# A change to a kernel

A Trainium2 kernel in raw Bass for eight cores. Each change is traced through the code before it is run; then its result is given, and at the end why.

## The inputs

From the reference program:

~~~python
kernel_name = 'mk_seq_preln_d2_jaxref_1024_8b3606'
~~~

The reference program's inputs, by name, type and shape, before any split over the cores:

~~~text
L0_attn_x: float32 [8, 2048, 1024]
L0_attn_Wq: float32 [1024, 1024]
L0_attn_bq: float32 [1024]
L0_attn_Wk: float32 [1024, 1024]
L0_attn_bk: float32 [1024]
L0_attn_Wv: float32 [1024, 1024]
L0_attn_bv: float32 [1024]
L0_attn_Wo: float32 [1024, 1024]
L0_attn_bo: float32 [1024]
L0_attn_decay_params: float32 [16, 2]
L0_attn_mix_weights: float32 [16, 2]
L0_ffn_weight: float32 [1024, 1024]
L0_ffn_bias: float32 [1024]
L1_attn_Wq: float32 [1024, 1024]
L1_attn_bq: float32 [1024]
L1_attn_Wk: float32 [1024, 1024]
L1_attn_bk: float32 [1024]
L1_attn_Wv: float32 [1024, 1024]
L1_attn_bv: float32 [1024]
L1_attn_Wo: float32 [1024, 1024]
L1_attn_bo: float32 [1024]
L1_attn_ln_gamma: float32 [1024]
L1_attn_ln_beta: float32 [1024]
L1_ffn_w_gate: float32 [2816, 1024]
L1_ffn_w_up: float32 [2816, 1024]
L1_ffn_w_down: float32 [1024, 2816]
~~~

## The kernel

This version passes the check below. Parts that the changes do not touch are left out, as marked.

~~~python
import numpy as np
import ml_dtypes
from contextlib import ExitStack
import concourse.bass as bass
import concourse.mybir as mybir
from concourse.bass_utils import run_bass_kernel_spmd
F32 = mybir.dt.float32
BF16 = mybir.dt.bfloat16
F16 = mybir.dt.float16
AF = mybir.ActivationFunctionType
ALU = mybir.AluOpType
AX = mybir.AxisListType
BFNP = ml_dtypes.bfloat16
T = 2048
D = 1024
NT = T // 128
NC = D // 128
NH = 16
NHP = 8
LNEPS = 1e-5
NI = 22
I_DIM = 2816
SB_LOW, SB_END = 16512, 229344
ND = 11
DN_AT = SB_END - (NI * D + 2 * NC * I_DIM) * 2
WG_AT = DN_AT + ND * D * 2
DN2_AT = WG_AT + NC * I_DIM * 2
WU_AT = DN2_AT + (NI - ND) * D * 2
class Space:
    def __init__(self, nc, prefix, at):
        self.nc, self.prefix, self.at = nc, prefix, at
    def __call__(self, name, shape, dtype):
        size = int(np.prod(shape[1:])) * mybir.dt.size(dtype)
        t = self.nc.alloc_sbuf_tensor_at(self.prefix + name, shape, dtype, offset=self.at)
        self.at += (size + 31) // 32 * 32
        assert self.at <= SB_END, (self.prefix + name, self.at)
        return t
class Tally:
    def __init__(self, nc, name):
        self.sem = nc.alloc_semaphore(name)
        self.n = 0
    def up(self):
        self.n += 1
        return 1
class Common:
    def __init__(self, nc):
        sp = Space(nc, "c_", SB_LOW)
# ... lines 48 to 66 stand in the diff
        self.w_loaded = nc.alloc_semaphore("ffn_weights_in")
        self.w_turned = nc.alloc_semaphore("ffn_weights_turned")
def layer_norm_stats(v, x, lst, c, bn, mean_var):
    for i in range(2):
        v.bn_stats(lst[:, c + 6 * i:c + 6 * i + 6], x[:, i * 512:(i + 1) * 512]).then_inc(bn.sem, bn.up())
# ... lines 72 to 76 left out
def block_scales(v, dv, xg, bm, nblk, qmax, eps):
    v.wait_ge(dv.sem, dv.n)
    v.tensor_reduce(bm[:, 0:nblk].unsqueeze(2), xg, AX.X, ALU.max,
                    apply_absolute_value=True).then_inc(dv.sem, dv.up())
# ... lines 81 to 88 left out
def quant_fp6(v, dv, x_ap, out_ap, scr, nblk, done, blk=32):
    W = nblk * blk
    bm, q = scr["bm"], scr["q8"]
# ... lines 92 to 102 left out
    v.tensor_tensor(qg, xg, rb, ALU.mult, saturate=False).then_inc(dv.sem, dv.up())
# ... lines 104 to 107 left out
class Prep:
    def __init__(self, nc, nm, at, jobs, slab, quant, blk):
        sb = Space(nc, nm, at)
        self.units = [(w, s, c, s0, ww) for w, s, nch, width, ww in jobs
                      for c in range(nch) for s0 in range(0, width, ww)]
# ... lines 113 to 115 left out
        self.scr["bm"] = sb("bm", [128, 3 * slab // blk], F32)
# ... lines 117 to 120 left out
        self.stored = [nc.alloc_semaphore(f"{nm}stored{i}") for i in range(2)]
    def load(self, sp, i):
        w, s, c, s0, ww = self.units[i]
        if i >= 2:
            sp.wait_ge(self.quantised, i - 1)
        sp.dma_start(out=self.wch[i % 2][:, 0:ww],
                     in_=w.ap()[c * 128:(c + 1) * 128, s0:s0 + ww]).then_inc(self.loaded[i % 2], 16)
    def sync_units(self, sp, a, b):
        if a == 0:
            self.load(sp, 0)
        for i in range(a, min(b, len(self.units))):
            if i + 1 < len(self.units):
                self.load(sp, i + 1)
            w, s, c, s0, ww = self.units[i]
            sp.wait_ge(self.quantised, i + 1)
            sp.dma_start(out=s.ap()[c * 128:(c + 1) * 128, s0:s0 + ww],
                         in_=self.wqb[i % 2][:, 0:ww]).then_inc(self.stored[i % 2], 16)
# ... lines 138 to 147 left out
    def sync_end(self, sp):
        n = len(self.units)
        sp.wait_ge(self.stored[0], 16 * ((n + 1) // 2))
        sp.wait_ge(self.stored[1], 16 * (n // 2))
class Prep4:
    def __init__(self, nc, nm, at, jobs):
        sb = Space(nc, nm, at)
        self.units = [(w, s, c, s0, ww) for w, s, nch, width, ww in jobs
                      for c in range(nch) for s0 in range(0, width, ww)]
# ... lines 157 to 159 left out
        self.bm = [sb(f"bm{i}", [128, 192], F32) for i in range(2)]
# ... lines 161 to 163 left out
        self.stored = [nc.alloc_semaphore(f"{nm}stored{i}") for i in range(4)]
        self.step = [nc.alloc_semaphore(f"{nm}lane_steps{i}") for i in range(2)]
        self.quantised = nc.alloc_semaphore(nm + "quantised")
    def load(self, sp, i):
        w, s, c, s0, ww = self.units[i]
        if i >= 4:
            sp.wait_ge(self.quantised, i - 3)
        sp.dma_start(out=self.wch[i % 4][:, 0:ww],
                     in_=w.ap()[c * 128:(c + 1) * 128, s0:s0 + ww]).then_inc(self.loaded[i % 4], 16)
    def sync_units(self, sp, turn, nturn, first):
        n = len(self.units)
        for i in range(3):
            self.load(sp, i)
        for i in range(n):
            if i + 3 < n:
                self.load(sp, i + 3)
            w, s, c, s0, ww = self.units[i]
            sp.wait_ge(self.quantised, i + 1)
            sp.dma_start(out=s.ap()[c * 128:(c + 1) * 128, s0:s0 + ww],
                         in_=self.wqb[i % 4][:, 0:ww]).then_inc(self.stored[i % 4], 16)
# ... lines 184 to 190 stand in the diff
            sp.wait_ge(self.stored[b], 16 * len(range(b, len(self.units), 4)))
    def lane(self, v, lane):
        for u in range(lane, len(self.units), 2):
            ww = self.units[u][4]
            nb, k, sem = ww // 16, 7 * (u // 2), self.step[lane]
            y, q, mag, bm, x = self.y[lane], self.q[lane], self.mag[lane], self.bm[lane], self.wch[u % 4]
# ... lines 197 to 201 left out
            v.tensor_reduce(bm[:, 0:nb].unsqueeze(2), xg, AX.X, ALU.max, apply_absolute_value=True).then_inc(sem, 1)
# ... lines 203 to 237 left out
def advance(steps, n):
    for _ in range(n):
        next(steps, None)
def build_fused():
    nc = bass.Bass("TRN2", target_bir_lowering=False)
    x0 = nc.dram_tensor("x", [T, D], F32, kind="ExternalInput")
    y = nc.dram_tensor("y", [T, D], F32, kind="ExternalOutput")
    x2 = nc.dram_tensor("xs2", [T, D], F32, kind="Internal")
    x3 = nc.dram_tensor("xs3", [T, D], F32, kind="Internal")
    def attn_dram(layer, pre):
# ... lines 248 to 254 stand in the diff
            d["gtab"] = nc.dram_tensor(pre + "gtab", [NH, NG], F16, kind="Internal")
        else:
# ... lines 257 to 259 left out
    dA = attn_dram(0, "a0_")
    f0_w = nc.dram_tensor("f0_w", [D, D], F32, kind="ExternalInput")
    f0_b = nc.dram_tensor("f0_b_row", [1, D], F32, kind="ExternalInput")
    f0_stg = nc.dram_tensor("f0_stg", [D, D], BF16, kind="Internal")
    dC = attn_dram(1, "a1_")
    f1_wg = nc.dram_tensor("f1_wg", [I_DIM, D], F32, kind="ExternalInput")
    f1_wu = nc.dram_tensor("f1_wu", [I_DIM, D], F32, kind="ExternalInput")
    f1_wd = nc.dram_tensor("f1_wd", [D, I_DIM], F32, kind="ExternalInput")
    stg_g = nc.dram_tensor("f1_stg_g", [I_DIM, D], BF16, kind="Internal")
    stg_u = nc.dram_tensor("f1_stg_u", [I_DIM, D], BF16, kind="Internal")
    stg_d = nc.dram_tensor("f1_stg_dn", [D, I_DIM], BF16, kind="Internal")
    cm = Common(nc)
    prep = Prep(nc, "p0_", cm.wo_at, [(f0_w, f0_stg, NC, D, D)], D, quant_fp6, 32)
    heads(nc, dv, "a0_", 0, cm, dA, x0, prep)
    rows0(nc, cm, dA, dC, x0, x2, f0_stg, f0_b)
    prep = Prep4(nc, "p1_", SB_END - 42 * 1024, [(f1_wd, stg_d, NC, I_DIM, 704), (f1_wg, stg_g, NI, D, D),
# ... lines 276 to 284 left out
def heads(nc, dv, pre, layer, cm, dram, x_d, prep):
    ctx = ExitStack()
    sb = Space(nc, pre, cm.rest)
    def ps(name, shape, dtype=F32):
        return ctx.enter_context(nc.psum_tensor(pre + name, shape, dtype))
    def sem(name):
        return nc.alloc_semaphore(pre + name)
# ... lines 292 to 313 stand in the diff
    psS = [ps("psS0", [128, 1024]), ps("psS1", [128, 1024])]
    pA, pB, pj = [ps("pA0", [128, 512]), ps("pA1", [128, 512])], ps("pB", [128, 512]), ps("pj", [128, 512])
    ptr = [pA[0].bitcast(BF16), pB.bitcast(BF16)]
    def pqk(i):
        return pA[1] if i < 8 and i % 2 else pj
    c_in = sem("consts_in")
# ... lines 320 to 328 stand in the diff
        vp, ve = sem("v_projected"), sem("v_copied")
        mk = sem("masked")
        dm_in, dist_in = sem("decays_in"), sem("dist_in")
        mix_v, mix_a = sem("mix_vector"), sem("mix_scalar")
# ... lines 333 to 344 stand in the diff
            if hp < 2 and layer == 1:
                continue
            if hp >= 2:
                g.wait_ge(qk, 8 * (hp - 1))
            for j, src in enumerate((dram["wqT"], dram["wkT"])):
# ... lines 350 to 359 stand in the diff
        for h2 in range(2):
            h = 2 * hp + h2
            sp.dma_start(out=emask[hp % 2][:, h2 * 4096:h2 * 4096 + 3968],
                         in_=bass.AP(dram["gtab"], h * NG, [[1, 128], [1, 3968]])).then_inc(em_in[hp % 2], 16)
    def sync_heads(sp):
        def load_x(t):
            if t >= 4:
                sp.wait_ge(u_s, t - 3)
            sp.dma_start(out=xt[t % 4], in_=x_d.ap()[t * 128:(t + 1) * 128, :]).then_inc(x_in[t % 4], 16)
        if layer == 0:
            load_x(0)
            sp.dma_start(out=eye[:], in_=cm.eye_d.ap()).then_inc(eye_in, 16)
# ... lines 372 to 381 stand in the diff
            sp.wait_ge(g_v, 4)
            sp.dma_start(out=dram["gtab"].ap(), in_=gtab).then_inc(tab_out, 16)
# ... lines 384 to 389 stand in the diff
                sp.dma_start(out=cm.wdT[1][:, n * D:(n + 1) * D], in_=prep.units[0][1].ap()[:, c * 128:(c + 1) * 128],
                             transpose=True).then_inc(cm.w_loaded, 16)
            prep.sync_units(sp, turn, NI - ND, 4 * NC)
            prep.sync_end(sp)
    def vector_heads(v):
# ... lines 395 to 407 left out
        def table(k):
            cw = min(1024, NG - 1024 * k)
            v.wait_ge(g_a, 2 * k + 2)
            v.tensor_tensor(gtab[:, 1024 * k:1024 * k + cw], gtmp[0][:, 0:cw], gtmp[1][:, 0:cw], ALU.add).then_inc(g_v, 1)
        def stats(t):
            v.wait_ge(x_in[t % 4], 16 * (t // 4 + 1))
            if t >= 2:
                v.wait_ge(u_s, t - 1)
            layer_norm_stats(v, xt[t % 4], lst, (t % 2) * 16, cm.bn, mv_s)
        def normalise(t):
            c0 = (t % 2) * 16
            v.wait_ge(rstd_s, t + 1)
            if t >= 2:
# ... lines 421 to 431 stand in the diff
            units = prep.vector_units(v, dv, 0, len(prep.units))
            stats(0)
            for t in range(NT):
# ... lines 435 to 458 stand in the diff
            if hp >= 2:
                v.wait_ge(sc, 64 * (hp - 1))
            v.tensor_scalar(qkb[j][hp % 2][:, ts * 512:(ts + 1) * 512], pqk(i)[:],
                            (bq, bk)[j][:, hp:hp + 1], None, ALU.add).then_inc(qe, 1)
        if layer == 0:
            for g in range(NSTEP):
                hp, qb, kc = g // 64, g // 16 % 4, g % 16
                if g % 64 == 0:
                    v.wait_ge(em_in[hp % 2], 32 * (hp // 2 + 1))
                c0 = (T - 1) + qb * 512 - kc * 128
                m3 = msk[g % NM][:].rearrange("p (h w) -> p h w", h=2)
                p3 = psS[g % 2][:].rearrange("p (h w) -> p h w", h=2)
                em = emask[hp % 2][:]
# ... lines 472 to 474 left out
                    v.wait_ge(ex, g - NM + 1)
                v.tensor_tensor(m3, p3, e3, ALU.mult).then_inc(mk, 1)
# ... lines 477 to 483 stand in the diff
            for h in range(64):
                advance(units, 2)
                if h % 2 == 0 and h >= 2:
                    weigh(h // 2 - 1)
                advance(units, 8)
                if h < 56:
                    qk_copy(8 + h)
            for _ in units:
                pass
        weigh(31)
    def scalar_heads(s):
# ... lines 495 to 501 left out
        def u_copy(t):
            s.wait_ge(tr, t + 1)
            s.activation(out=u_fm[:].rearrange("p (c w) -> p c w", c=NC)[:, :, t * 128:(t + 1) * 128],
                         in_=ptr[t % 2][:].rearrange("p (c w) -> p c w", c=NC), func=AF.Identity,
                         bias=np.float32(0.0)).then_inc(cp, 1)
        def qk_copy(i):
            hp, (j, ts) = i // 8, GROUPS[i % 8]
            s.wait_ge(qk, i + 1)
            if hp >= 2:
                s.wait_ge(sc, 64 * (hp - 1))
            s.activation(out=qkb[j][hp % 2][:, ts * 512:(ts + 1) * 512], in_=pqk(i)[:], func=AF.Identity,
                         bias=(bq, bk)[j][:, hp:hp + 1]).then_inc(qe, 1)
        def table(k):
            cw = min(1024, NG - 1024 * k)
            if k == 0:
                s.wait_ge(dist_in, 16)
            else:
                s.wait_ge(g_v, k)
# ... lines 520 to 532 stand in the diff
                    s.activation(out=dm[:, 2:4], in_=dm[:, 2:4], func=AF.Exp).then_inc(mix_a, 1)
                if t == 6:
                    s.wait_ge(mix_v, 6)
                    s.activation(out=dm[:, 2:4], in_=dm[:, 2:4], func=AF.Ln).then_inc(mix_a, 1)
# ... lines 537 to 543 stand in the diff
        def recip(b):
            s.wait_ge(pvd, 16 * (b + 1))
            s.activation(out=lsum[:], in_=pB[:], func=AF.Ln).then_inc(lnd, 1)
            s.wait_ge(lnd, b + 1)
            if b:
                s.wait_ge(at, b)
            s.activation(out=rec[:], in_=lsum[:], func=AF.Exp, scale=np.float32(-1.0)).then_inc(rc, 1)
        for g in range(NSTEP):
            if g >= NE:
                s.wait_ge(pvd, g - NE + 1)
            if layer == 0:
                s.wait_ge(mk, g + 1)
# ... lines 556 to 565 left out
    def tensor_heads(pe):
        def transposes(t):
            if t == 0:
                pe.wait_ge(eye_in, 16)
            pe.wait_ge(u_s, t + 1)
            if t >= 2:
                pe.wait_ge(cp, t - 1)
            for c in range(NC):
                inst = pe.transpose(ptr[t % 2][:, c * 128:(c + 1) * 128], ubf[t % 2][:, c * 128:(c + 1) * 128], eye[:])
            inst.then_inc(tr, 1)
        def v_project(t):
            if t == 0:
                pe.wait_ge(wv_in, 16)
            pe.wait_ge(cp, t + 1)
            if t >= 2:
                pe.wait_ge(ve, t - 1)
            for half in range(2):
                for c in range(NC):
                    inst = pe.matmul(psS[t % 2][:, half * 512:(half + 1) * 512],
                                     u_fm[:, c * T + t * 128:c * T + (t + 1) * 128],
                                     wv[:, c * D + half * 512:c * D + half * 512 + 512], start=(c == 0), stop=(c == NC - 1))
            inst.then_inc(vp, 1)
        def qk_project(i, c):
            hp, (j, ts) = i // 8, GROUPS[i % 8]
            if c == 0:
                if i % 8 == 0:
                    pe.wait_ge(w_in[hp % 2], 32 * (layer * NHP // 2 + hp // 2 + 1))
# ... lines 593 to 596 left out
            w0, u = j * D + c * 128, u_fm[:, c * T + ts * 512:c * T + (ts + 1) * 512]
            pe.matmul(pqk(i)[0:64, :], wqk[hp % 2][:, w0:w0 + 64], u, start=(c == 0), stop=(c == NC - 1),
                      tile_position=(0, 0))
            inst = pe.matmul(pqk(i)[64:128, :], wqk[hp % 2][:, w0 + 64:w0 + 128], u, start=(c == 0), stop=(c == NC - 1),
                             tile_position=(0, 64))
# ... lines 602 to 612 stand in the diff
            for c in range(NC):
                qk_project(i, c)
        scores_read = mk if layer == 0 else ex
        q_need = {0: 2, 4: 3, 8: 4, 12: 5, 16: 6, 32: 7, 48: 8}
        def scores(g):
            hp, qb, kc = g // 64, g // 16 % 4, g % 16
            qsl, ksl = slice(qb * 512, (qb + 1) * 512), slice(kc * 128, (kc + 1) * 128)
            q, k = qkb[0][hp % 2], qkb[1][hp % 2]
            if g % 64 in q_need:
                pe.wait_ge(qe, 8 * hp + q_need[g % 64])
# ... lines 623 to 627 left out
        def weighted(g):
            hp, b, kc = g // 64, g // 16, g % 16
            vb = kc * D + hp * 128
            e, first, last = ebf[g % NE], kc == 0, kc == NT - 1
# ... lines 632 to 657 left out
def rows0(nc, cm, dA, dC, x_d, y_d, stg, fb_d):
    ctx = ExitStack()
    sb = Space(nc, "r0_", cm.rest)
    def ps(name, shape, dtype=F32):
        return ctx.enter_context(nc.psum_tensor("r0_" + name, shape, dtype))
# ... lines 663 to 671 stand in the diff
    u32 = sb("u32", [128, D], F32)
    q8, bm = sb("q8", [128, D], FP8), sb("bm", [128, 3 * 32], F32)
    xqb, xqT = [sb(f"xqb{i}", [128, D], BF16) for i in range(2)], [sb(f"xqT{i}", [128, D], BF16) for i in range(2)]
    ub = [sb(f"ub{i}", [128, D], BF16) for i in range(3)]
# ... lines 676 to 683 stand in the diff
    fm, fa, mvb, rsb, ubs = sem("ffn"), sem("ffn_added"), sem("mean_var1"), sem("rstd1"), sem("u1")
    tu, cu, vm, vc = sem("u1_transposed"), sem("u1_copied"), sem("v_projected"), sem("v_copied")
    small = Tally(nc, "r0_scalar_steps")
    def sync_r0(sp):
        def load(t):
# ... lines 689 to 700 stand in the diff
                sp.wait_ge(ubs, t)
            sp.dma_start(out=y_d.ap()[t * 128:(t + 1) * 128, :], in_=xt[t % 4][:]).then_inc(st[t % 4], 16)
            if t + 3 < NT:
                load(t + 3)
# ... lines 705 to 713 stand in the diff
            for j, src in enumerate((dC["wqT"], dC["wkT"])):
# ... lines 715 to 720 stand in the diff
            q3 = q8[:].rearrange("p (n i) -> p n i", i=32)
            v.wait_ge(ua, t + 1)
            if t:
# ... lines 724 to 730 stand in the diff
            v.tensor_tensor(q3, u3, bm[:, 64:96].unsqueeze(2).broadcast_to([128, 32, 32]), ALU.mult,
                            saturate=False).then_inc(q.sem, q.up())
            v.wait_ge(q.sem, q.n)
            if t >= 2:
# ... lines 735 to 760 stand in the diff
    def scalar_r0(s):
        def rstd(lst, c, out):
            s.activation(out=lst[:, c:c + 1], in_=lst[:, c + 13:c + 14], func=AF.Ln, bias=cm.epsb[:, 0:1]).then_inc(small.sem, small.up())
            s.wait_ge(small.sem, small.n)
            s.activation(out=lst[:, c + 14:c + 15], in_=lst[:, c:c + 1], func=AF.Exp, scale=np.float32(-0.5)).then_inc(small.sem, small.up())
# ... lines 766 to 772 stand in the diff
                rstd(lsta, c, rsa)
                s.wait_ge(rsa, t + 1)
                if t:
# ... lines 776 to 782 stand in the diff
                             in_=pu[:].rearrange("p (c w) -> p c w", c=NC), func=AF.Copy).then_inc(cu, 1)
            if t < NT:
# ... lines 785 to 787 left out
                s.activation(out=xqT[t % 2][:], in_=pxq[:], func=AF.Copy).then_inc(cq, 1)
            if 1 <= t <= NT:
# ... lines 790 to 795 left out
                s.activation(out=ub[k % 3][:], in_=xt[k % 4][:], func=AF.Identity, scale=lstb[:, c + 14:c + 15],
                             bias=lstb[:, c + 15:c + 16]).then_inc(ubs, 1)
    def tensor_r0(pe):
        def out_project(t, fs):
# ... lines 800 to 812 stand in the diff
        out_project(0, 1)
        for t in range(NT + 2):
            if t + 1 < NT:
                out_project(t + 1, 0)
            if 2 <= t:
# ... lines 818 to 821 left out
                for c in range(NC):
                    inst = pe.transpose(pu[:, c * 128:(c + 1) * 128], ub[k % 3][:, c * 128:(c + 1) * 128], eye[:])
                inst.then_inc(tu, 1)
            if t < NT:
# ... lines 826 to 828 left out
                for c in range(NC):
                    inst = pe.transpose(pxq[:, c * 128:(c + 1) * 128], xqb[t % 2][:, c * 128:(c + 1) * 128], eye[:])
# ... lines 831 to 833 left out
            if 2 <= t:
                k = t - 2
                pe.wait_ge(cu, k + 1)
                if k == 0:
                    pe.wait_ge(wv_in, 16)
                else:
                    pe.wait_ge(vc, k)
                for fs in range(2):
                    for c in range(NC):
                        inst = pe.matmul(pv[:, fs * 512:(fs + 1) * 512], u_fm[:, c * T + k * 128:c * T + (k + 1) * 128],
                                         wv[:, c * D + fs * 512:c * D + (fs + 1) * 512], start=(c == 0), stop=(c == NC - 1))
                inst.then_inc(vm, 1)
# ... lines 846 to 860 stand in the diff
        block.gpsimd(gpsimd_r0)
        block.vector(vector_r0)
# ... lines 863 to 865 left out
def rows1(nc, cm, dram, x_d, y_d, stgs):
    ctx = ExitStack()
    sb = Space(nc, "r1_", SB_LOW + 8192 + NHP * T * 2 + NC * D * 2)
    def ps(name, shape, dtype=F32):
        return ctx.enter_context(nc.psum_tensor("r1_" + name, shape, dtype))
    def sem(name):
        return nc.alloc_semaphore("r1_" + name)
    NX, NS, NPT = 4, 4, 4
    attn, ones, wo, lst, eye = cm.attn, cm.ones, cm.wo[1], cm.lst, cm.eye
    gb = sb("gb", [128, 2 * D], F32)
    xt = [sb(f"xt{i}", [128, D], F32) for i in range(NX)]
    wrow = [sb(f"wrow{i}", [128, D], BF16) for i in range(NS)]
    yv = [sb(f"y{i}", [128, D], F32) for i in range(2)]
    lst2 = Space(nc, "r1_", SB_LOW + 7168)("lst2", [128, 2 * 16], F32)
    assert sb.at <= WG_AT
    wgT, wuT = (Space(nc, "f1_", at)(name, [128, NC * I_DIM], BF16) for at, name in ((WG_AT, "wgT"), (WU_AT, "wuT")))
# ... lines 882 to 888 stand in the diff
    def share(t):
        return range(min(3 * t, len(gates)), min(3 * t + 3, len(gates)))
# ... lines 891 to 897 stand in the diff
            if n >= NS:
                sp.wait_ge(turned, n - NS + 1)
            sp.dma_start(out=wrow[n % NS][:], in_=stg.ap()[r * 128:(r + 1) * 128, :]).then_inc(row_in[n % NS], 16)
        load(0)
        sp.dma_start(out=gb[:], in_=dram["gb"].ap().broadcast_to([128, 2 * D])).then_inc(gb_in, 16)
        for n in share(0):
            rows(n)
        for t in range(1, NX - 1):
            load(t)
        for t in range(NT):
            if t + NX - 1 < NT:
                load(t + NX - 1)
            for n in share(t + 1):
                rows(n)
# ... lines 912 to 918 stand in the diff
            g.wait_ge(us, t + 1)
            g.tensor_tensor(xt[t % NX][:], xt[t % NX][:], gb[:, D:2 * D], ALU.add).then_inc(xb, 1)
    def vector_r1(v):
        def finish(t):
# ... lines 923 to 926 left out
            v.scalar_tensor_tensor(out=xt[t % NX][:], in0=yv[t % 2][:], scalar=lst2[:, c + 14:c + 15], in1=xt[t % NX][:],
                                   op0=ALU.mult, op1=ALU.add).then_inc(xo, 1)
        v.wait_ge(gb_in, 16)
        for t in range(NT):
# ... lines 931 to 933 left out
            v.tensor_add(yv[t % 2][:], po[t % 2][:], yv[t % 2][:]).then_inc(ya, 1)
            v.wait_ge(ya, t + 1)
            if t >= 2:
                v.wait_ge(xo, t - 1)
# ... lines 938 to 941 left out
            v.scalar_tensor_tensor(out=yv[t % 2][:], in0=yv[t % 2][:], scalar=lst2[:, c + 12:c + 13], in1=gb[:, 0:D],
                                   op0=ALU.subtract, op1=ALU.mult).then_inc(zs, 1)
        finish(NT - 1)
# ... lines 945 to 951 stand in the diff
                         bias=lst[:, c + 15:c + 16]).then_inc(us, 1)
        def weight_copy(n):
            w, stg, r = gates[n]
            s.wait_ge(turned, n + 1)
            s.activation(out=w[:].rearrange("p (c i) -> p c i", c=NC)[:, :, r * 128:(r + 1) * 128],
                         in_=ptr[n % NPT][:].rearrange("p (c i) -> p c i", c=NC), func=AF.Copy).then_inc(cm.w_turned, 1)
        u(0)
        for t in range(NT):
            c = (t % 2) * 16
            s.wait_ge(mv, t + 1)
            s.activation(out=lst2[:, c + 15:c + 16], in_=lst2[:, c + 13:c + 14], func=AF.Ln, bias=cm.epsb[:, 0:1]).then_inc(ln, 1)
            s.wait_ge(ln, t + 1)
            s.activation(out=lst2[:, c + 14:c + 15], in_=lst2[:, c + 15:c + 16], func=AF.Exp, scale=np.float32(-0.5)).then_inc(rs, 1)
# ... lines 965 to 968 left out
    def tensor_r1(pe):
        def transposes(n):
            pe.wait_ge(row_in[n % NS], 16 * (n // NS + 1))
            if n >= NPT:
                pe.wait_ge(cm.w_turned, n - NPT + 1)
            for c in range(NC):
# ... lines 975 to 980 stand in the diff
                    transposes(n)
            if t >= 2:
                pe.wait_ge(ya, t - 1)
            for fs in range(2):
                fsl = slice(fs * 512, (fs + 1) * 512)
# ... lines 986 to 992 stand in the diff
                transposes(n)
    with nc.Block() as block:
# ... lines 995 to 1019 left out
def ffn1(nc, cm, x_d, y_d, stg_d, weights):
    ctx = ExitStack()
    sb = Space(nc, "f1_", SB_LOW + 8192)
    def ps(name, shape, dtype=F32):
        return ctx.enter_context(nc.psum_tensor("f1_" + name, shape, dtype))
    def sem(name):
        return nc.alloc_semaphore("f1_" + name)
    NQ = 8
# ... lines 1028 to 1030 left out
    xt = [sb(f"xt{i}", [128, D], F32) for i in range(3)]
# ... lines 1032 to 1036 left out
    bm = [sb(f"bm{i}", [128, 96], F32) for i in range(4)]
    qb = [sb(f"qb{i}", [128, 512], BF16) for i in range(NQ)]
    xqT = [sb(f"xqT{i}", [128, D], BF16) for i in range(2)]
# ... lines 1040 to 1044 left out
    x_in, st = [sem(f"x_in{i}") for i in range(3)], [sem(f"stored{i}") for i in range(3)]
# ... lines 1046 to 1052 left out
    pieces, at, group = ffn1_order()
    def width(p):
        return 512 if p[0] == "x" else ISL[p[2]][1] - ISL[p[2]][0]
    def load(sp, t):
        if t >= 3:
            sp.wait_ge(st[t % 3], 16 * (t // 3))
        sp.dma_start(out=xt[t % 3][:], in_=x_d.ap()[t * 128:(t + 1) * 128, :]).then_inc(x_in[t % 3], 16)
# ... lines 1060 to 1266 left out
    def tensor_f1(pe):
        def transposes(p):
            e, n = group[p], at[p]
            pe.wait_ge(qs, n + 1)
            if e >= 2:
                pe.wait_ge(ev, e - 1)
            for c in range(width(p) // 128):
                inst = pe.transpose(ptr[e % 2][:, c * 128:(c + 1) * 128], qb[n % NQ][:, c * 128:(c + 1) * 128], eye[:])
            inst.then_inc(tr, 1)
        def gate_up(m):
# ... lines 1277 to 1288 left out
            for c in range(NC):
                inst = pe.matmul(pu[m % 2][:, 0:i1 - i0], xqT[t % 2][:, c * 128:(c + 1) * 128],
                                 wuT[:, c * I_DIM + i0:c * I_DIM + i1], start=(c == 0), stop=(c == NC - 1))
            inst.then_inc(um, 1)
        def down(m):
# ... lines 1294 to 1300 left out
            for ic in range(i0 // 128, i1 // 128):
                wd, w0 = (cm.wdT[0], ic * D) if ic < ND else (cm.wdT[1], (ic - ND) * D)
                for fs in range(2):
                    inst = pe.matmul(pd[:, fs * 512:(fs + 1) * 512], hqT[m % 3][:, ic * 128 - i0:ic * 128 - i0 + 128],
# ... lines 1305 to 1328 left out
def _attn_host_inputs(Wq, bq, Wk, bk, Wv, bv, Wo, bo):
    d = {}
    d["wqT"] = np.ascontiguousarray(Wq.T)
    d["wkT"] = np.ascontiguousarray(Wk.T)
    d["wvT"] = np.ascontiguousarray(Wv.T)
# ... lines 1334 to 1340 stand in the diff
def _get_prog(name, builder):
    if name not in _progs:
# ... lines 1343 to 1379 left out
~~~

## The check

Each version is built for the chip and then run in the instruction-level simulator with its race detector on. The run must end, and the outputs must be finite and agree with the reference within bounds. A version can fail by a data race, a semaphore race, a deadlock, NaN or inf, wrong values, a read of memory that it has not written, or a refusal by the build. The simulator fills memory that was never written with NaN and refuses most reads of bytes that still belong to an earlier tile. The race detector takes semaphore waits and drains, with what follows from them, as order. Queue order serves between TensorE's matmuls and transposes, except in the row-tile case below; on another engine it does not order a compute instruction's write after an earlier compute instruction's read, whatever the distance. It also counts as data races, when nothing orders them, two engines on one PSUM bank and 32-partition quadrant, reads included; two matmuls from different row tiles of one tiling mode into one bank and quadrant; and two Pool instructions in which different Q7 cores both read or both write the same 16 partitions, the cores being counted from each operand's start partition. A wait on an engine's compute instruction covers its earlier compute instructions. Most reads of SBUF or PSUM bytes last written under another tensor's name are refused, padding included.

## Change 1, to the kernel above

~~~diff
--- before.py
+++ after.py
@@ -48,19 +48,24 @@
         self.eye, self.ones = sp("eye", [128, 128], BF16), sp("ones", [128, 128], BF16)
         self.epsb = sp("epsb", [128, 1], F32)
         self.lst = sp("lst", [128, NT * 16], F32)
-        self.bo = [sp(f"bo{i}", [1, D], BF16) for i in range(2)]
+        self.bo = sp("bo", [1, D], BF16)
         sp.at = SB_LOW + 8192
         self.attn = sp("attn", [128, NHP * T], BF16)
         self.u_fm = sp("u_fm", [128, NC * T], BF16)
         self.v_all = sp("v_all", [128, NT * D], BF16)
         self.wqk = [sp(f"wqk{i}", [128, 2 * D], BF16) for i in range(2)]
         self.rest = sp.at
+        self.wf = Space(nc, "c_", self.rest)("wf", [128, NC * D], BF16)
+        self.wf_in = nc.alloc_semaphore("first_ffn_weight_in")
+        self.bo_in = nc.alloc_semaphore("bo_row_in")
         self.wo_at = SB_END - NC * D * 2
         self.wo = [Space(nc, "c_", self.wo_at)("wo0", [128, NC * D], BF16), self.u_fm[:, 0:NC * D]]
         self.dist = nc.inline_tensor(np.abs(np.arange(NG, dtype=np.float32) - (T - 1)).reshape(1, NG), name="dist")
         self.eye_d = nc.inline_tensor(np.eye(128, dtype=BFNP), name="eye_bf")
         self.qk_in = [nc.alloc_semaphore(f"qk_weights_in{i}") for i in range(2)]
         self.bn = Tally(nc, "half_statistics")
+        self.x_in = [nc.alloc_semaphore(f"x_in{i}") for i in range(4)]
+        self.x_st = [nc.alloc_semaphore(f"x_stored{i}") for i in range(4)]
         self.wdT = [Space(nc, "c_", DN_AT)("wd0", [128, ND * D], BF16),
                     Space(nc, "c_", DN2_AT)("wd1", [128, (NI - ND) * D], BF16)]
         self.wo_in = [nc.alloc_semaphore(f"wo_in{i}") for i in range(2)]
@@ -184,7 +189,7 @@
             if first + 4 <= i < first + 4 + nturn:
                 if i == first + 4:
                     for b in range(4):
-                        sp.wait_ge(self.stored[b], 16 * len(range(b, first, 4)))
+                        sp.wait_ge(self.stored[b], 16 * len(range(b, i + 1, 4)))
                 turn(sp, i - first - 4)
     def sync_end(self, sp):
         for b in range(4):
@@ -248,7 +253,7 @@
         d = {}
         for nm, shape in (("wqT", [D, D]), ("wkT", [D, D]), ("wvT", [D, D]),
                           ("woT", [D, D]), ("bq_pc", [128, NC]), ("bk_pc", [128, NC]),
-                          ("bv_row", [1, D]), ("bo_row", [1, D])):
+                          ("bv_pc", [128, NC]), ("bo_row", [1, D])):
             d[nm] = nc.dram_tensor(pre + nm, shape, F32, kind="ExternalInput")
         if layer == 0:
             d["dpmix"] = nc.dram_tensor(pre + "dpmix", [NH, 4], F32, kind="ExternalInput")
@@ -292,22 +297,22 @@
     LAG = 3 if layer == 0 else 2
     NE, NM = LAG + 2, 3
     attn, u_fm, v_all, wqk, eye, ones, epsb = cm.attn, cm.u_fm, cm.v_all, cm.wqk, cm.eye, cm.ones, cm.epsb
-    bq, bk = sb("bq", [128, NC], F32), sb("bk", [128, NC], F32)
+    if layer == 0:
+        emask = [sb(f"emask{i}", [128, 2 * 4096], F16) for i in range(2)]
+    bq, bk, bv = [sb(n, [128, NC], F32) for n in ("bq", "bk", "bv")]
     qkb = [[sb(f"{n}b{i}", [128, T], BF16) for i in range(2)] for n in "qk"]
     ebf = [sb(f"ebf{i}", [128, 1024], BF16) for i in range(NE)]
     if layer == 1:
         assert sb.at + 2 * 512 * 4 <= DN2_AT
-    lsum, rec = sb("lsum", [128, 512], F32), sb("rec", [128, 512], F32)
+    lsum, rec, mean = [sb(n, [128, 512], F32) for n in ("lsum", "rec", "mean")]
     if layer == 0:
         lst = sb("lst", [128, 2 * 16], F32)
         msk = [sb(f"msk{i}", [128, 1024], F32) for i in range(NM)]
-        emask = [sb(f"emask{i}", [128, 2 * 4096], F16) for i in range(2)]
         dm = sb("dm", [16, 8], F32)
         dist, gtmp = emask[1].bitcast(F32)[0:16, 0:NG], [msk[n][0:16, :] for n in range(2)]
         gtab = emask[0][0:16, 0:NG]
         a32 = attn.bitcast(F32)
         xt = [a32[:, i * D:(i + 1) * D] for i in range(2)] + [qkb[j][1].bitcast(F32)[:, 0:D] for j in range(2)]
-        bvb = a32[:, 2 * D:3 * D]
         ubf = [attn[:, 6 * D + i * D:7 * D + i * D] for i in range(2)]
         wv = attn[:, 8 * D:16 * D]
         assert sb.at <= cm.wo_at
@@ -320,9 +325,9 @@
     w_in = cm.qk_in
     qk, qe = sem("qk_projected"), sem("qk_copied")
     sc, ex, pvd = sem("scores"), sem("exps"), sem("pv_done")
-    lnd, rc, at = sem("sums_log"), sem("recip"), sem("attn_written")
+    lnd, rc, at, biased = sem("sums_log"), sem("recip"), sem("attn_weighted"), sem("attn_biased")
     if layer == 0:
-        bv_in, wv_in, c_one, eye_in = sem("bv_in"), sem("wv_in"), sem("ones_set"), sem("eye_in")
+        wv_in, c_one, eye_in = sem("wv_in"), sem("ones_set"), sem("eye_in")
         x_in = [sem(f"x_in{i}") for i in range(4)]
         mv_s, ln_s, rstd_s, u_s = sem("mean_var"), sem("ln_var"), sem("rstd"), sem("u_written")
         tr, cp = sem("transposed"), sem("u_fm_copied")
@@ -333,12 +338,23 @@
         g_a, g_v, tab_out = sem("decay_exp"), sem("decay_summed"), sem("decays_out")
         em_in = [sem(f"emask_in{i}") for i in range(2)]
     def gpsimd_heads(g):
+        def bias(b):
+            if b == 0:
+                g.wait_ge(c_in, 48)
+            g.wait_ge(at, b + 1)
+            g.tensor_scalar(attn[:, (b // 4) * T + (b % 4) * 512:(b // 4) * T + (b % 4 + 1) * 512], mean[:],
+                            bv[:, b // 4:b // 4 + 1], None, ALU.add).then_inc(biased, 1)
         if layer == 0:
             g.dma_start(out=wv.rearrange("p (c f) -> p c f", c=NC),
                         in_=dram["wvT"].ap().rearrange("(c p) f -> p c f", p=128)).then_inc(wv_in, 16)
         for hp in range(NHP):
+            if hp == 0 and layer == 0:
+                g.wait_ge(u_s, 6)
+            if hp == 1 and layer == 0:
+                prep.sync_units(g, 0, len(prep.units))
+            for b in range(max(4 * hp - 12, 0), max(4 * hp - 8, 0)):
+                bias(b)
             if hp == 2 and layer == 0:
-                prep.sync_units(g, 0, len(prep.units))
                 prep.sync_end(g)
                 g.dma_start(out=cm.wo[0][:].rearrange("p (c f) -> p c f", c=NC),
                             in_=dram["woT"].ap().rearrange("(c p) f -> p c f", p=128)).then_inc(cm.wo_in[0], 16)
@@ -350,10 +366,14 @@
                 g.dma_start(out=wqk[hp % 2][:, j * D:(j + 1) * D].rearrange("p (c f) -> p c f", c=NC),
                             in_=src.ap().rearrange("(c p) f -> p c f", p=128)
                             [:, :, hp * 128:(hp + 1) * 128]).then_inc(w_in[hp % 2], 16)
+        for b in range(20, 27):
+            bias(b)
         if layer == 1:
             g.wait_ge(qk, 8 * NHP)
             g.dma_start(out=cm.wo[1].rearrange("p (c f) -> p c f", c=NC),
                         in_=dram["woT"].ap().rearrange("(c p) f -> p c f", p=128)).then_inc(cm.wo_in[1], 16)
+        for b in range(27, 32):
+            bias(b)
     def load_emask(sp, hp):
         if hp >= 2:
             sp.wait_ge(mk, 64 * (hp - 1))
@@ -372,10 +392,10 @@
             for t in range(1, 4):
                 load_x(t)
             sp.dma_start(out=dm[:, 0:4], in_=dram["dpmix"].ap()).then_inc(dm_in, 16)
-            sp.dma_start(out=bvb, in_=dram["bv_row"].ap().broadcast_to([128, D])).then_inc(bv_in, 16)
             sp.dma_start(out=dist, in_=cm.dist.ap().broadcast_to([16, NG])).then_inc(dist_in, 16)
         sp.dma_start(out=bq[:], in_=dram["bq_pc"].ap()).then_inc(c_in, 16)
         sp.dma_start(out=bk[:], in_=dram["bk_pc"].ap()).then_inc(c_in, 16)
+        sp.dma_start(out=bv[:], in_=dram["bv_pc"].ap()).then_inc(c_in, 16)
         if layer == 0:
             for t in range(4, NT):
                 load_x(t)
@@ -384,6 +404,11 @@
             sp.wait_ge(tab_out, 16)
             for hp in range(NHP):
                 load_emask(sp, hp)
+            prep.sync_end(sp)
+            sp.wait_ge(mk, 64 * (NHP - 1))
+            for c in range(NC):
+                sp.dma_start(out=cm.wf[:, c * D:(c + 1) * D], in_=prep.units[0][1].ap()[:, c * 128:(c + 1) * 128],
+                             transpose=True).then_inc(cm.wf_in, 16)
         else:
             def turn(sp, n):
                 c = ND + n
@@ -421,11 +446,6 @@
                 v.wait_ge(tr, t - 1)
             v.tensor_scalar(ubf[t % 2], xt[t % 4], lst[:, c0 + 12:c0 + 13], lst[:, c0 + 14:c0 + 15],
                             ALU.subtract, ALU.mult).then_inc(u_s, 1)
-        def v_copy(t):
-            if t == 0:
-                v.wait_ge(bv_in, 16)
-            v.wait_ge(vp, t + 1)
-            v.tensor_tensor(v_all[:, t * D:(t + 1) * D], psS[t % 2][:], bvb, ALU.add).then_inc(ve, 1)
         if layer == 0:
             v.memset(epsb[:], LNEPS).then_inc(c_one, 1)
             v.memset(ones[:], 1.0).then_inc(c_one, 1)
@@ -435,24 +455,21 @@
                 if t + 1 < NT:
                     stats(t + 1)
                 normalise(t)
-                if t >= 2:
-                    v_copy(t - 2)
                 if t == 4:
                     decays()
                 if t == 5:
                     mix()
-                if 7 <= t < 11:
-                    table(t - 7)
-                if t >= 3:
-                    advance(units, 6)
-            v_copy(NT - 2)
-            v_copy(NT - 1)
+                if 8 <= t < 12:
+                    table(t - 8)
+                if t >= 4:
+                    advance(units, 4)
             for _ in units:
                 pass
         def weigh(b):
             v.wait_ge(rc, b + 1)
-            v.tensor_mul(attn[:, (b // 4) * T + (b % 4) * 512:(b // 4) * T + (b % 4 + 1) * 512],
-                         pA[b % 2][:], rec[:]).then_inc(at, 1)
+            if b:
+                v.wait_ge(biased, b)
+            v.tensor_mul(mean[:], pA[b % 2][:], rec[:]).then_inc(at, 1)
         def qk_copy(i):
             hp, (j, ts) = i // 8, GROUPS[i % 8]
             v.wait_ge(qk, i + 1)
@@ -477,7 +494,7 @@
                 if kc == 4 and g >= 16:
                     weigh(g // 16 - 1)
         else:
-            v.wait_ge(c_in, 32)
+            v.wait_ge(c_in, 48)
             for i in range(8):
                 qk_copy(i)
             units = prep.vector_units(v)
@@ -520,13 +537,20 @@
             for n in range(2):
                 s.activation(out=gtmp[n][:, 0:cw], in_=dist[:, 1024 * k:1024 * k + cw], func=AF.Exp, scale=dm[:, n:n + 1],
                              bias=dm[:, 2 + n:3 + n]).then_inc(g_a, 1)
+        def v_copy(t):
+            s.wait_ge(vp, t + 1)
+            s.activation(out=v_all[:, t * D:(t + 1) * D], in_=psS[t % 2][:], func=AF.Identity,
+                         bias=np.float32(0.0)).then_inc(ve, 1)
         if layer == 0:
             s.wait_ge(c_one, 1)
             rstd(0)
-            for t in range(NT):
+            for t in range(NT + 4):
                 if t + 1 < NT:
                     rstd(t + 1)
-                u_copy(t)
+                if t < NT:
+                    u_copy(t)
+                if t >= 4:
+                    v_copy(t - 4)
                 if t == 4:
                     s.wait_ge(mix_v, 3)
                     s.activation(out=dm[:, 0:2], in_=dm[:, 0:2], func=AF.Ln).then_inc(mix_a, 1)
@@ -537,7 +561,7 @@
                     s.wait_ge(mix_a, 3)
                 if 7 <= t < 11:
                     table(t - 7)
-        s.wait_ge(c_in, 32)
+        s.wait_ge(c_in, 48)
         if layer == 0:
             for i in range(8):
                 qk_copy(i)
@@ -602,11 +626,11 @@
             if c == NC - 1:
                 inst.then_inc(qk, 1)
         if layer == 0:
-            transposes(0)
-            for t in range(NT):
-                if t + 1 < NT:
-                    transposes(t + 1)
-                v_project(t)
+            for t in range(NT + 3):
+                if t < NT:
+                    transposes(t)
+                if t >= 3:
+                    v_project(t - 3)
             pe.wait_ge(ve, NT)
             pe.wait_ge(c_one, 2)
         for i in range(8):
@@ -663,9 +687,9 @@
     def sem(name):
         return nc.alloc_semaphore("r0_" + name)
     attn, u_fm, v_all, eye, ones, wo = cm.attn, cm.u_fm, cm.v_all, cm.eye, cm.ones, cm.wo[0]
-    wf, wv = sb("wf", [128, NC * D], BF16), sb("wv", [128, NC * D], BF16)
-    bvb = sb("bvb", [128, D], F32)
-    fbr = sb("fbr", [1, D], BF16)
+    sb.at += 2 * NC * D
+    wf, wv = cm.wf, sb("wv", [128, NC * D], BF16)
+    bob, fbb, qeps = sb("bob", [128, D], F32), sb("fbb", [128, D], F32), sb("qeps", [128, 32], F32)
     lsta = sb("lsta", [128, 2 * 16], F32)
     lstb = cm.lst
     xt = [sb(f"xt{i}", [128, D], F32) for i in range(4)]
@@ -676,8 +700,9 @@
     assert sb.at <= cm.wo_at
     po, pf, pv = ps("po", [128, 1024]), ps("pf", [128, 1024]), ps("pv", [128, 1024])
     pxq, pu = ps("pxq", [128, 1024], BF16), ps("pu", [128, 1024], BF16)
-    wf_in, wv_in, row_in, bv_in = sem("wf_in"), sem("wv_in"), sem("rows_in"), sem("bv_in")
-    x_in, st = [sem(f"x_in{i}") for i in range(4)], [sem(f"stored{i}") for i in range(4)]
+    wv_in, bo_in, fb_in, qe_set = sem("wv_in"), sem("bo_in"), sem("fb_in"), sem("quant_floor_set")
+    xo, xf = sem("x_out_bias"), sem("x_ffn_bias")
+    x_in, st = cm.x_in, cm.x_st
     om, oa, mva, rsa, ua = sem("projected"), sem("added"), sem("mean_var"), sem("rstd"), sem("u")
     q, tq, cq = Tally(nc, "r0_quant"), sem("xq_transposed"), sem("xq_copied")
     xq = sem("quantised")
@@ -689,12 +714,11 @@
             if t >= 4:
                 sp.wait_ge(st[t % 4], 16 * (t // 4))
             sp.dma_start(out=xt[t % 4][:], in_=x_d.ap()[t * 128:(t + 1) * 128, :]).then_inc(x_in[t % 4], 16)
-        for t in range(3):
-            load(t)
-        for c in range(NC):
-            sp.dma_start(out=wf[:, c * D:(c + 1) * D], in_=stg.ap()[:, c * 128:(c + 1) * 128],
-                         transpose=True).then_inc(wf_in, 16)
-        sp.dma_start(out=bvb[:], in_=dC["bv_row"].ap().broadcast_to([128, D])).then_inc(bv_in, 16)
+        load(0)
+        sp.dma_start(out=bob[:], in_=dA["bo_row"].ap().broadcast_to([128, D])).then_inc(bo_in, 16)
+        load(1)
+        sp.dma_start(out=fbb[:], in_=fb_d.ap().broadcast_to([128, D])).then_inc(fb_in, 16)
+        load(2)
         for t in range(NT):
             sp.wait_ge(fa, t + 1)
             if t >= 1:
@@ -705,9 +729,12 @@
         for i in range(4):
             sp.wait_ge(st[i], 16 * (NT // 4))
     def gpsimd_r0(g):
-        g.dma_start(out=cm.bo[0][:], in_=dA["bo_row"].ap()).then_inc(row_in, 16)
-        g.dma_start(out=fbr[:], in_=fb_d.ap()).then_inc(row_in, 16)
-        g.dma_start(out=cm.bo[1][:], in_=dC["bo_row"].ap()).then_inc(row_in, 16)
+        def out_bias(t):
+            g.wait_ge(x_in[t % 4], 16 * (t // 4 + 1))
+            g.tensor_tensor(xt[t % 4][:], xt[t % 4][:], bob[:], ALU.add).then_inc(xo, 1)
+        def ffn_bias(t):
+            g.wait_ge(ua, t + 1)
+            g.tensor_tensor(xt[t % 4][:], xt[t % 4][:], fbb[:], ALU.add).then_inc(xf, 1)
         g.dma_start(out=wv[:].rearrange("p (c f) -> p c f", c=NC),
                     in_=dC["wvT"].ap().rearrange("(c p) f -> p c f", p=128)).then_inc(wv_in, 16)
         for hp in range(2):
@@ -715,6 +742,15 @@
                 g.dma_start(out=cm.wqk[hp][:, j * D:(j + 1) * D].rearrange("p (c f) -> p c f", c=NC),
                             in_=src.ap().rearrange("(c p) f -> p c f", p=128)
                             [:, :, hp * 128:(hp + 1) * 128]).then_inc(cm.qk_in[hp], 16)
+        g.dma_start(out=cm.bo[:], in_=dC["bo_row"].ap()).then_inc(cm.bo_in, 16)
+        g.wait_ge(bo_in, 16)
+        out_bias(0)
+        out_bias(1)
+        g.wait_ge(fb_in, 16)
+        for t in range(NT):
+            ffn_bias(t)
+            if t + 2 < NT:
+                out_bias(t + 2)
     def vector_r0(v):
         def quant(t):
             u3 = u32[:].rearrange("p (n i) -> p n i", i=32)
@@ -724,7 +760,8 @@
                 v.wait_ge(xq, t)
             v.tensor_reduce(bm[:, 0:32].unsqueeze(2), u3, AX.X, ALU.max, apply_absolute_value=True).then_inc(q.sem, q.up())
             v.wait_ge(q.sem, q.n)
-            v.tensor_scalar(bm[:, 32:64], bm[:, 0:32], 2.0 ** 6 / 7.5, 2.0 ** 6 * 1e-30, ALU.mult, ALU.max).then_inc(q.sem, q.up())
+            v.scalar_tensor_tensor(out=bm[:, 32:64], in0=bm[:, 0:32], scalar=2.0 ** 6 / 7.5, in1=qeps[:],
+                                   op0=ALU.mult, op1=ALU.max).then_inc(q.sem, q.up())
             v.wait_ge(q.sem, q.n)
             v.reciprocal(bm[:, 64:96], bm[:, 32:64]).then_inc(q.sem, q.up())
             v.wait_ge(q.sem, q.n)
@@ -735,26 +772,23 @@
                 v.wait_ge(tq, t - 1)
             v.tensor_tensor(xqb[t % 2][:].rearrange("p (n i) -> p n i", i=32), q3,
                             bm[:, 32:64].unsqueeze(2).broadcast_to([128, 32, 32]), ALU.mult).then_inc(xq, 1)
-        for t in range(NT + 3):
+        v.memset(qeps[:], 2.0 ** 6 * 1e-30).then_inc(qe_set, 1)
+        v.wait_ge(qe_set, 1)
+        for t in range(NT + 1):
             if t < NT:
-                v.wait_ge(x_in[t % 4], 16 * (t // 4 + 1))
+                v.wait_ge(xo, t + 1)
                 v.wait_ge(om, t + 1)
                 v.tensor_add(xt[t % 4][:], po[:], xt[t % 4][:]).then_inc(oa, 1)
                 v.wait_ge(oa, t + 1)
                 if t >= 2:
                     v.wait_ge(ua, t - 1)
                 layer_norm_stats(v, xt[t % 4], lsta, (t % 2) * 16, cm.bn, mva)
-            if 3 <= t:
-                v.wait_ge(vm, t - 2)
-                if t == 3:
-                    v.wait_ge(bv_in, 16)
-                v.tensor_tensor(v_all[:, (t - 3) * D:(t - 2) * D], pv[:], bvb[:], ALU.add).then_inc(vc, 1)
             if t < NT:
                 quant(t)
             if 1 <= t <= NT:
                 k = t - 1
                 v.wait_ge(fm, k + 1)
-                v.wait_ge(ua, k + 1)
+                v.wait_ge(xf, k + 1)
                 v.tensor_add(xt[k % 4][:], pf[:], xt[k % 4][:]).then_inc(fa, 1)
                 v.wait_ge(fa, k + 1)
                 layer_norm_stats(v, xt[k % 4], lstb, k * 16, cm.bn, mvb)
@@ -766,7 +800,7 @@
             s.activation(out=lst[:, c + 1:c + 2], in_=lst[:, c + 12:c + 13], func=AF.Copy, scale=np.float32(-1.0)).then_inc(small.sem, small.up())
             s.wait_ge(small.sem, small.n)
             s.activation(out=lst[:, c + 15:c + 16], in_=lst[:, c + 1:c + 2], func=AF.Copy, scale=lst[:, c + 14:c + 15]).then_inc(out, 1)
-        for t in range(NT + 2):
+        for t in range(NT + 3):
             if t < NT:
                 c = (t % 2) * 16
                 s.wait_ge(mva, t + 1)
@@ -776,7 +810,11 @@
                     s.wait_ge(xq, t)
                 s.activation(out=u32[:], in_=xt[t % 4][:], func=AF.Identity, scale=lsta[:, c + 14:c + 15],
                              bias=lsta[:, c + 15:c + 16]).then_inc(ua, 1)
-            if 2 <= t:
+            if 3 <= t:
+                k = t - 3
+                s.wait_ge(vm, k + 1)
+                s.activation(out=v_all[:, k * D:(k + 1) * D], in_=pv[:], func=AF.Copy).then_inc(vc, 1)
+            if 2 <= t < NT + 2:
                 k = t - 2
                 s.wait_ge(tu, k + 1)
                 s.activation(out=u_fm[:].rearrange("p (c w) -> p c w", c=NC)[:, :, k * 128:(k + 1) * 128],
@@ -800,13 +838,11 @@
             fsl = slice(fs * 512, (fs + 1) * 512)
             if t == 0 and fs == 0:
                 pe.wait_ge(cm.wo_in[0], 16)
-                pe.wait_ge(row_in, 48)
             if t and fs == 0:
                 pe.wait_ge(oa, t)
             for g in range(NHP):
-                pe.matmul(po[:, fsl], attn[:, g * T + t * 128:g * T + (t + 1) * 128],
-                          wo[:, g * D + fs * 512:g * D + (fs + 1) * 512], start=(g == 0), stop=False)
-            inst = pe.matmul(po[:, fsl], ones[0:1, :], cm.bo[0][0:1, fsl], start=False, stop=True)
+                inst = pe.matmul(po[:, fsl], attn[:, g * T + t * 128:g * T + (t + 1) * 128],
+                                 wo[:, g * D + fs * 512:g * D + (fs + 1) * 512], start=(g == 0), stop=(g == NHP - 1))
             if fs:
                 inst.then_inc(om, 1)
         out_project(0, 0)
@@ -846,15 +882,14 @@
             if t < NT:
                 pe.wait_ge(cq, t + 1)
                 if t == 0:
-                    pe.wait_ge(wf_in, 16 * NC)
+                    pe.wait_ge(cm.wf_in, 16 * NC)
                 else:
                     pe.wait_ge(fa, t)
                 for fs in range(2):
                     fsl = slice(fs * 512, (fs + 1) * 512)
                     for c in range(NC):
-                        pe.matmul(pf[:, fsl], xqT[t % 2][:, c * 128:(c + 1) * 128],
-                                  wf[:, c * D + fs * 512:c * D + (fs + 1) * 512], start=(c == 0), stop=False)
-                    inst = pe.matmul(pf[:, fsl], ones[0:1, :], fbr[0:1, fsl], start=False, stop=True)
+                        inst = pe.matmul(pf[:, fsl], xqT[t % 2][:, c * 128:(c + 1) * 128],
+                                         wf[:, c * D + fs * 512:c * D + (fs + 1) * 512], start=(c == 0), stop=(c == NC - 1))
                 inst.then_inc(fm, 1)
     with nc.Block() as block:
         block.sync(sync_r0)
@@ -882,7 +917,7 @@
     po = [ps(f"po{i}", [128, 1024]) for i in range(2)]
     ptr = [ps(f"ptr{i}", [128, 1024], BF16) for i in range(NPT)]
     gb_in, row_in, turned = sem("gamma_beta_in"), [sem(f"weight_rows_in{i}") for i in range(NS)], sem("weights_transposed")
-    x_in, st = [sem(f"x_in{i}") for i in range(NX)], [sem(f"stored{i}") for i in range(NX)]
+    x_in, st, past = cm.x_in, cm.x_st, NT // 4
     om, us, ya, mv, ln, rs, zs, xb, xo = (sem("projected"), sem("u"), sem("y"), sem("mean_var"),
                                           sem("ln_var"), sem("rstd"), sem("z"), sem("x_beta"), sem("x_next"))
     gates = [(w, stg, r) for r in range(NI) for w, stg in ((wgT, stgs[0]), (wuT, stgs[1]))]
@@ -891,7 +926,7 @@
     def sync_r1(sp):
         def load(t):
             if t >= NX:
-                sp.wait_ge(st[t % NX], 16 * (t // NX))
+                sp.wait_ge(st[t % NX], 16 * (past + t // NX))
             sp.dma_start(out=xt[t % NX][:], in_=x_d.ap()[t * 128:(t + 1) * 128, :]).then_inc(x_in[t % NX], 16)
         def rows(n):
             w, stg, r = gates[n]
@@ -912,7 +947,7 @@
             sp.wait_ge(xo, t + 1)
             sp.dma_start(out=y_d.ap()[t * 128:(t + 1) * 128, :], in_=xt[t % NX][:]).then_inc(st[t % NX], 16)
         for i in range(NX):
-            sp.wait_ge(st[i], 16 * len(range(i, NT, NX)))
+            sp.wait_ge(st[i], 16 * (past + NT // NX))
     def gpsimd_r1(g):
         g.wait_ge(gb_in, 16)
         for t in range(NT):
@@ -945,7 +980,7 @@
     def scalar_r1(s):
         def u(t):
             c = t * 16
-            s.wait_ge(x_in[t % NX], 16 * (t // NX + 1))
+            s.wait_ge(x_in[t % NX], 16 * (past + t // NX + 1))
             if t >= 2:
                 s.wait_ge(xo, t - 1)
             s.activation(out=yv[t % 2][:], in_=xt[t % NX][:], func=AF.Identity, scale=lst[:, c + 14:c + 15],
@@ -975,6 +1010,7 @@
                 inst = pe.transpose(ptr[n % NPT][:, c * 128:(c + 1) * 128], wrow[n % NS][:, c * 128:(c + 1) * 128], eye[:])
             inst.then_inc(turned, 1)
         pe.wait_ge(cm.wo_in[1], 16)
+        pe.wait_ge(cm.bo_in, 16)
         for t in range(NT):
             if t >= 2:
                 for n in share(t - 2):
@@ -986,7 +1022,7 @@
                 for g in range(NHP):
                     pe.matmul(po[t % 2][:, fsl], attn[:, g * T + t * 128:g * T + (t + 1) * 128],
                               wo[:, g * D + fs * 512:g * D + (fs + 1) * 512], start=(g == 0), stop=False)
-                inst = pe.matmul(po[t % 2][:, fsl], ones[0:1, :], cm.bo[1][0:1, fsl], start=False, stop=True)
+                inst = pe.matmul(po[t % 2][:, fsl], ones[0:1, :], cm.bo[0:1, fsl], start=False, stop=True)
             inst.then_inc(om, 1)
         for t in range(NT - 2, NT):
             for n in share(t):
@@ -1334,7 +1370,7 @@
     d["woT"] = np.ascontiguousarray(Wo.T)
     d["bq_pc"] = np.ascontiguousarray(bq.reshape(NC, 128).T)
     d["bk_pc"] = np.ascontiguousarray(bk.reshape(NC, 128).T)
-    d["bv_row"] = np.ascontiguousarray(bv.reshape(1, D))
+    d["bv_pc"] = np.ascontiguousarray(bv.reshape(NC, 128).T)
     d["bo_row"] = np.ascontiguousarray(bo.reshape(1, D))
     return d
 _progs = {}
~~~

### Trace

1. The hunks in order.
- Common: one `bo` row; `wf` at `self.rest`, with `wf_in`, `bo_in`; shared `x_in`, `x_st`.
- Prep4: the waits before `turn` count `range(b, i + 1, 4)`.
- DRAM and host: `bv_row` becomes `bv_pc`.
- heads space: emask moves first; `bv` and `mean` are new; `bvb` goes.
- heads semaphores: `biased` is added, `bv_in` dropped, `c_in` reaches 48.
- Pool: `bias(b)` adds `bv` to `mean` and writes attn; `sync_units` moves to hp 1; hp 0 waits for `u_s` 6.
- Sync: loads `bv`; transposes the first FFN weight into `wf` at the end.
- Vector and Scalar: `v_copy` moves to Scalar; `weigh` writes `mean`.
- PE: `v_project` lags by 3.
- rows0: `wf` from Common, `bob`, `fbb`, `qeps`; Pool adds the biases; the one-row matmuls go; the V copy moves to Scalar.
- rows1: shared semaphores with offset `past`; `bo_in`.

2. Is `wf` safe over the heads buffers? `rest` = 16512 + 8192 + 3*32768 + 2*4096 = 131200. `wf` takes 16384 bytes, and so does `emask[0]` (8192 F16), the first buffer of layer 0. `emask[0]` serves even hp, the last being hp 6, steps 384 to 447. `sp.wait_ge(mk, 64 * (NHP - 1))` waits for 448, so those reads are done. `prep.sync_end(sp)` waits for every staged store. In rows0 `sb.at += 2 * NC * D` skips the same 16384 bytes, and PE waits `cm.wf_in` for 128. Closed.

3. Layer 0 space: 32768 + 96 + 4*4096 + 5*2048 + 3*2048 + 128 + 3*4096 + 32 = 78080, so the end is 209280, against `cm.wo_at` = 229344 - 16384 = 212960. It fits by 3680 bytes, and a printed assert covers it.

4. Layer 1 space, same code with NE = 4 and no emask: 3*32 + 16384 + 4*2048 = 24672, so `sb.at` is 155872 after `ebf`. The limit: DN_AT = 229344 - (22528 + 45056)*2 = 94176; WG_AT = 94176 + 22528 = 116704; DN2_AT = 116704 + 45056 = 161760. The assert `sb.at + 2 * 512 * 4 <= DN2_AT` tests 159968 and holds. It still counts two [128, 512] F32 buffers, but `lsum, rec, mean = [...]` now places three: lsum 155872 to 157920, rec to 159968, mean 159968 to 162016. So `mean` reaches 256 bytes past DN2_AT, its columns 448 to 511. `wdT[1]` ("wd1") starts at 161760, so those bytes are also its columns 0 to 127. `Space` only asserts SB_END, so nothing printed refuses this.

5. Are the two live together? `turn` in layer 1 runs `sp.dma_start(out=cm.wdT[1][:, n * D:(n + 1) * D], ..., transpose=True).then_inc(cm.w_loaded, 16)`. With n = 0 it writes bytes 161760 to 163808 of each partition, the tail of `mean` included. It is issued at i = first + 4 = 36 in `sync_units`. The units printed are 32 for f1_wd, then 22 of f1_wg and the rest after, so 36 is midway through heads, interleaved with the Vector loop `for h in range(64)`, which calls `advance(units, ...)` and `weigh(h // 2 - 1)`. Finally `weigh(31)` follows all units.

6. Does a wait order them? SP waits `quantised` for 37 before that DMA, which covers Vector's weighs issued before that quantisation. Later weighs, certainly `weigh(31)`, write all of `mean[:]` after `rc` and `biased`. Those semaphores come from Scalar and Pool, and none carries `w_loaded`. The Trainium skill's DMA page tells a kernel author to order a DMA by its own completion count, and not by sharing a queue or engine. Pool's `bias(b)` reads `mean[:]` after `at`, also without that count. So DMA write against a Pool read is unordered. Moreover the weighs leave `mean` values in wd1, which ffn1's `down` would read under another name later. This is a fault that no schedule avoids.

7. Could something in layer 0 stop the run earlier? Pool order: hp 0 waits `u_s` 6, which needs only Vector and Scalar. At hp 1, `sync_units` needs `quantised`, which Vector drives in its norm loop and in `for _ in units`. hp 3 runs bias 0 to 3, then waits `qk` 16, whose projections belong to hp 0 and 1. hp 4 runs bias 4 to 7 and waits 24; the weights of hp 2 were loaded at hp 2. After hp 7, bias 20 to 26 run, and of Pool's counts `weigh(b)` needs only `biased` b. No cycle appears.

8. Norm loop: PE `v_project(t - 3)` waits `cp` t - 2, and Scalar `v_copy(t - 4)` waits `vp` t - 3. Scalar at t = 7 does table(0), Vector at t = 8 adds it, and Scalar at t = 8 waits `g_v` 1, while `rstd(8)` at t = 7 already frees `normalise(8)`. The last v_copy is t = 19, giving `ve` 16. Ends cleanly.

9. `mean` single buffer: `weigh(b)` waits `biased` b, so Pool's read of block b - 1 is done; `bias(b)` waits `at` b + 1. Both Pool operands lie in SBUF and start at partition 0, so core ownership agrees. `c_in` totals 48 over three loads, and every wait asks for all 48. The V bias passes through normalised weights, so adding it afterwards keeps the value.

10. rows0: `out_bias(t + 2)` waits `x_in`; Vector adds after `xo`; `ffn_bias(t)` waits `ua` t + 1, after Vector's add and Scalar's read; Vector's second add waits `xf`. `pv` is guarded by `vm` and `vc`, `qeps` by `qe_set`. Dropping the `row_in` wait matches the removed row matmuls. In rows1, `x_in` holds 64 from rows0, and `past` = 4 adds exactly 64. The hidden lines of rows0 are not judged.

11. Prep4's new count: at i = 36, units 0 to 36 have been issued for storing, and the counts equal all increments issued, so it is exact and can complete.

12. Weighing: steps 2, 3 and 7 to 11 leave nothing open on the printed lines. Steps 4 to 6 give an overlap of 256 bytes between `mean` and wd1 in layer 1, used by an SP transpose DMA, Vector and Pool, with no order between the DMA and a Pool read. A refusal of Pool's read under another name is possible if the DMA lands between a weigh and its bias, but the unordered access is certain. The forecast is a data race in the second attention's heads.

Verdict before the run: it fails with a data race (chance of passing: 4 in 100).

### Result

The version deadlocked.

~~~text
DeadlockException: Deadlock detected!
simulate(): machine quiescent with 5 timeline(s) still parked — deadlock:
  Core 0: PL waits for DVE, DVE waits for PL.
  Core 0: PL is stuck at I-161 (EventSemaphore, just before kernel.py:366): a0_u_written (Sem143) is 5 and must be >= 6. DVE I-355 (TensorScalarPtr, kernel.py:447) would add 1, but comes 17 instructions after I-338, where DVE is stuck; 10 more instructions would add to it.
  Core 0: DVE is stuck at I-338 (EventSemaphore, just before kernel.py:84): p0_loaded0 (Sem118) is 0 and must be >= 16. PL I-164 (DMACopy, kernel.py:131) would add 16, but comes 3 instructions after I-161, where PL is stuck; 3 more instructions would add to it.
  Core 0: ACT is stuck at I-2248 (EventSemaphore, just before kernel.py:515): a0_mean_var (Sem140) is 6 and must be >= 7. DVE I-352 (BNStatsAggregate, kernel.py:78) would add 1, but comes 14 instructions after I-338, where DVE is stuck; 9 more instructions would add to it.
  Core 0: PE is stuck at I-4308 (EventSemaphore, just before kernel.py:598): a0_u_written (Sem143) is 5 and must be >= 6. DVE I-355 (TensorScalarPtr, kernel.py:447) would add 1, but comes 17 instructions after I-338, where DVE is stuck; 10 more instructions would add to it.
  Core 0: SP is stuck at I-108 (EventSemaphore, just before kernel.py:388): a0_u_written (Sem143) is 5 and must be >= 6. DVE I-355 (TensorScalarPtr, kernel.py:447) would add 1, but comes 17 instructions after I-338, where DVE is stuck; 10 more instructions would add to it.
~~~

## Trying a fix

Pool holds at `a0_u_written` 5, needing 6, before it reaches hp 1 and `prep.sync_units`. Vector's loop at t = 4 runs `normalise(4)`, the fifth increment, then `advance(units, 4)`, whose first unit waits for `p0_loaded0` 16. Only Pool's later load supplies it, while `normalise(5)`, the sixth increment, stands behind that wait. ACT, PE and SP wait behind Vector. The added `g.wait_ge(u_s, 6)` closes the cycle. The wait guards none of the buffers Pool loads next, so a count of 5 keeps the delayed loads and leaves Vector's schedule alone. Separately, the overlap in trace steps 4 to 6 holds: layer 1's `mean` ends at 162016, past DN2_AT = 161760. The 2048 bytes from WU_AT = 184288 to the second preparation at 186336 hold it.

~~~diff
--- before.py
+++ after.py
@@ -305,5 +305,6 @@
     if layer == 1:
         assert sb.at + 2 * 512 * 4 <= DN2_AT
-    lsum, rec, mean = [sb(n, [128, 512], F32) for n in ("lsum", "rec", "mean")]
+    lsum, rec = [sb(n, [128, 512], F32) for n in ("lsum", "rec")]
+    mean = (sb if layer == 0 else Space(nc, pre, WU_AT))("mean", [128, 512], F32)
     if layer == 0:
         lst = sb("lst", [128, 2 * 16], F32)
@@ -350,5 +351,5 @@
         for hp in range(NHP):
             if hp == 0 and layer == 0:
-                g.wait_ge(u_s, 6)
+                g.wait_ge(u_s, 5)
             if hp == 1 and layer == 0:
                 prep.sync_units(g, 0, len(prep.units))
~~~

`normalise(4)` precedes the first `advance`, so Pool's count of 5 arrives and the loads follow. Layer 0 keeps its space total. In layer 1 `mean` spans exactly 184288 to 186336: wd1's eleven 2048-byte columns end where it starts and Prep4 begins where it ends. Later gate weights reuse it only after the heads. The remaining risk is a fault in left-out lines or in the moved V copies that the deadlock hid. Chance of passing: 84 in 100.

The patched version passed the check.

The run confirms that the stall is gone and the check passes; the patched version was not run on a chip. The count of 5 cures the cycle and keeps all but one increment of the added delay. Starting `advance` at t = 5 would also break it. The move of `mean` removes the recounted overlap with wd1, but no run tested that hunk alone, so its race stays unproven by a run. The later user of those bytes is `wuT`, the up weights, and not the gate weights; wd1's "eleven 2048-byte columns" are eleven blocks of `D` BF16 columns.

## Why change 1 failed

The rule comes from the code: an engine runs its own list in order, and a wait is met only if the increments it counts do not sit behind something that needs what this engine issues after that wait.

Before the change, Pool called `sync_units` at `hp == 2` with no printed wait on Vector before it. A chip would hang too, since the cycle lies in the program's own semaphores.

The trace in hindsight. Step 7 is the wrong one: "hp 0 waits `u_s` 6, which needs only Vector and Scalar." It assumed that Vector reaches `normalise(5)` unaided, while the same step says that Vector drives `quantised` in its norm loop. Setting `if t >= 4: advance(units, 4)` against the value 6 would have shown it.

Step 8 followed the loop without `advance`, so "Ends cleanly" was also false. Step 7's "No cycle appears", and step 12's claim that steps 7 to 11 leave nothing open and its forecast of a data race, fall with them.

Steps 4 to 6 name a second fault whose numbers recount correctly. It lies in layer 1, which the failing run never reached, so no run showed its race. "No schedule avoids" did not help: a stall in layer 0 is met first.

To carry over. When a change adds a wait before the loads that one engine issues, count how many increments the other engine makes before it first needs one of those loads. The waited value must not exceed that count.
